# A change to a kernel

A Trainium2 kernel in raw Bass. Each change is traced through the code before it is run; then its result is given, and at the end why.

## The inputs

The reference program's inputs, by name, type and shape:

~~~text
x: float32 [12500, 64]
src: int32 [412500]
dst: int32 [412500]
edge_attr_4: float32 [412500, 4]
L0_gnn_weight: float32 [64, 64]
L1_gnn_Wm1: float32 [132, 64]
L1_gnn_bm1: float32 [64]
L1_gnn_gm1: float32 [64]
L1_gnn_betm1: float32 [64]
L1_gnn_Wm2: float32 [64, 64]
L1_gnn_bm2: float32 [64]
L1_gnn_gm2: float32 [64]
L1_gnn_betm2: float32 [64]
L1_gnn_Wu1: float32 [128, 64]
L1_gnn_bu1: float32 [64]
L1_gnn_gu1: float32 [64]
L1_gnn_betu1: float32 [64]
L1_gnn_Wu2: float32 [64, 64]
L1_gnn_bu2: float32 [64]
L1_gnn_gu2: float32 [64]
L1_gnn_betu2: float32 [64]
~~~

## The kernel

This version passes the check below. Parts that the changes do not touch are left out, as marked.

~~~python
from contextlib import ExitStack
import numpy as np
import concourse.bass as bass
from concourse import mybir
F32 = mybir.dt.float32
BF16 = mybir.dt.bfloat16
I32 = mybir.dt.int32
ALU = mybir.AluOpType
ACT = mybir.ActivationFunctionType
AX = mybir.AxisListType.X
ds = bass.ds
P = 128
N, D, E = 12500, 64, 412500
NCH = -(-N // P)
NC = NCH + 1
NFAKE = NCH * P
NROW = NC * P
# ... lines 18 to 23 left out
REC = 8
TB = 16
NBLK = -(-(COLS + 2 * NC) // TB)
NBLK += NBLK % 2
NT = NBLK * TB
SLOTS = NT * P
NPR = NT // 2
TCOL = -(-NPR // P)
ROW = 68
INVLAM, SQ, LAM, REAL = D, D + 1, D + 2, D + 3
NIT = 7
CPI = NCH // NIT
AGW = D + 1
# ... lines 37 to 41 left out
def build(nc, x, src, dst, attr, w0t, wm1, bm1, gm1, betm1, wm2, bm2, gm2, betm2,
          wu1, bu1, gu1, betu1, wu2, bu2, gu2, betu2, out):
    ctx = ExitStack()
    dram = lambda name, shape, dt: nc.dram_tensor(name, shape, dt, kind="Internal").ap()
    rec_d = dram("rec_d", ((NBLK + 2) * P * TB, REC), F32)
    ids_d = dram("ids_d", (TCOL * P,), I32)
    h0_d = dram("h0_d", (NROW, ROW), F32)
    rows_d = dram("rows_d", (NBLK + 2, P, TB * ROW), F32)
    b_d = dram("b_d", (NROW, D), F32)
    e1_d = dram("e1_d", (NBLK + 2, P, TB * D), F32)
    rec_blk = rec_d.rearrange("(k p t) w -> k p (t w)", p=P, t=TB)
    with ctx:
        def sb(name, shape, dt=F32):
            return ctx.enter_context(nc.sbuf_tensor(name, shape, dt))
        phase_sems = []
        def sem(name):
            s = nc.alloc_semaphore(name)
            phase_sems.append(s)
            return s
        def end_phase():
            nc.all_engine_barrier()
            nc.clear_and_free_semaphores(phase_sems)
            nc.all_engine_barrier()
            phase_sems.clear()
        X = sb("X", [P, NCH, D])
        HA = sb("HA", [P, NC * (D + AGW)])
        HB = HA[:, 0:NC * D]
        AG = HA[:, NC * D:NC * (D + AGW)]
        ids = sb("ids", [1, TCOL * P], I32)
        iota_f = sb("iota_f", [P, P])
        iota_i = sb("iota_i", [P, P], I32)
        iota_b = sb("iota_b", [P, P], BF16)
        ident = sb("ident", [P, P])
        ident_b = sb("ident_b", [P, P], BF16)
# ... lines 76 to 81 stand in the diff
        def take(words, dt=F32):
            a = big[:, top[0]:top[0] + words]
            top[0] += words
            assert top[0] <= BIG, top[0]
            return a if dt == F32 else a.bitcast(dt)
        ps = ctx.enter_context(nc.psum_tensor("ps", [P, 4096], F32))
        passed = {e: nc.alloc_semaphore(f"passed_{e}") for e in ("v", "a", "p", "t", "s")}
        def hold(eng, who, s, value):
            eng.wait_ge(s, value)
            eng.sem_inc(passed[who], 1)
        def chain(eng, s, loop=False):
            k = [0]
            def link(ins):
                k[0] += 1
                ins.then_inc(s, 1)
                eng.wait_ge(s, k[0])
            def done():
                eng.wait_ge(s, k[0])
                eng.sem_inc(s, -k[0])
            return (link, done) if loop else (link, k)
        def chunks_of(eng, t):
            _, c = nc.values_load_multi_w_load_instructions(
# ... lines 104 to 112 stand in the diff
                gp.iota(iota_i[:, :], [[1, P]], base=0, channel_multiplier=0).then_inc(s_p, 1)
                gp.memset(ident[:, :], 0.0).then_inc(s_p, 1)
# ... lines 115 to 120 stand in the diff
                gp.affine_select(out=padrow[:, :], in_=padrow[:, :], compare_op=ALU.is_gt, fill=1.0,
                                 base=N, pattern=[[-P, NCH]], channel_multiplier=-1).then_inc(s_p, 1)
                for n, off in enumerate((-D, 0, D)):
                    gp.affine_select(out=fold[:, :], in_=fold[:, :], compare_op=ALU.not_equal, fill=1.0,
                                     base=off, pattern=[[-1, P]], channel_multiplier=1).then_inc(s_p, 1)
                    gp.wait_ge(s_p, 8 + n)
                gp.memset(HB[:, :], 0.0).then_inc(s_p, 1)
                gp.memset(AG[:, :], 0.0).then_inc(s_p, 1)
            @block.vector
            def _(v):
                v.memset(X[:, :, :], 0.0).then_inc(s_c, 1)
                v.wait_ge(s_p, 10)
# ... lines 133 to 138 stand in the diff
                full = (NCH - 1) * P
                sp.dma_start(X[:, 0:NCH - 1, :], x[0:full, :].rearrange("(c p) d -> p c d", p=P)).then_inc(s_ld, 16)
                sp.dma_start(X[0:N - full, NCH - 1, :], x[full:N, :]).then_inc(s_ld, 16)
                sp.wait_ge(s_ld, 32)
        def layernorm(v, link, mean, var, tmp):
            link(v.tensor_reduce(mean, X[:, :, :], AX, ALU.add))
            link(v.tensor_scalar(mean, mean, 1.0 / D, None, ALU.mult))
            link(v.tensor_tensor(H3, X[:, :, :], bcast(mean, D), ALU.subtract))
            link(v.tensor_tensor(tmp, H3, H3, ALU.mult))
            link(v.tensor_reduce(var, tmp, AX, ALU.add))
            link(v.tensor_scalar(var, var, 1.0 / D, EPS, ALU.mult, ALU.add))
        def refine(v, link, root, of, tmp):
            link(v.reciprocal(tmp, root))
            link(v.tensor_tensor(tmp, tmp, of, ALU.mult))
            link(v.tensor_tensor(root, root, tmp, ALU.add))
            link(v.tensor_scalar(root, root, 0.5, None, ALU.mult))
        def layernorm_end(v, link, var, root, tmp):
            refine(v, link, root, var, tmp)
            link(v.reciprocal(var, root))
            link(v.tensor_tensor(H3, H3, bcast(var, D), ALU.mult))
# ... lines 159 to 176 left out
        ROWS = take(NC * ROW).rearrange("p (c w) -> p c w", w=ROW)
# ... lines 178 to 180 left out
        sv = [take(NC) for _ in range(12)]
        s_v, s_a, s_t, s_w, s_st = (sem(f"n0_{k}") for k in "vatws")
        g_in, g_tr, g_cp, g_mm, g_out = (sem(f"n0g_{k}") for k in ("in", "tr", "cp", "mm", "out"))
        NPAIR = CPI // 2
        M3 = MX.rearrange("p (c d) -> p c d", d=D)
        XN, MN, VA, RT, LP, LM, SE, T1, T2, AT, RC, HN = [a[:, 0:NCH] for a in sv]
        ta, tt, tv = [0], [0], [0]
        with nc.Block() as block:
            @block.sync
            def _(sp):
# ... lines 191 to 194 left out
                sp.dma_start(h0_d.rearrange("(c p) w -> p c w", p=P), ROWS).then_inc(s_st, 16)
                sp.wait_ge(s_st, 48)
            @block.vector
            def _(v):
# ... lines 199 to 208 left out
                with v.Fori(0, NIT) as i:
                    v.tensor_copy(stage, HB[:, ds(i * (CPI * D), CPI * D)]).then_inc(g_in, 1)
# ... lines 211 to 250 left out
            def _(a):
                a.wait_ge(s_v, 7)
                a.activation(RT, VA, ACT.Sqrt).then_inc(s_a, 1)
                with a.Fori(0, NIT) as i:
                    hold(a, "a", g_tr, i + 1)
                    a.activation(hT, ps[:, 0:CPI * D], ACT.Copy).then_inc(g_cp, 1)
                a.wait_ge(s_v, 20)
                a.activation(XN, T1, ACT.Sqrt).then_inc(s_a, 1)
                a.activation(MN, T2, ACT.Sqrt).then_inc(s_a, 1)
# ... lines 260 to 286 left out
        S = AG[:, COLS:COLS + COLS // 2].bitcast(BF16)
# ... lines 288 to 319 left out
        s_v, s_cnt, s_cntd, s_tot, s_mm, s_pool, s_ld, s_bl, s_rk, s_clr, s_blank, s_ids, s_init = (
            sem(f"so_{k}") for k in ("v", "cnt", "cntd", "tot", "mm", "pool", "ld", "bl", "rk", "clr", "blank", "ids", "init"))
        s_cnta, s_over = sem("so_cnta"), sem("so_over")
        s_r, s_p, s_q = (sem(f"so_{k}") for k in ("chain", "pos", "step"))
        att_in = [sem(f"so_att{b}") for b in range(2)]
        st_rdy = [sem(f"so_stage{b}") for b in range(2)]
        scat = [sem(f"so_scatter{b}") for b in range(2)]
        sc_free = [sem(f"so_free{b}") for b in range(2)]
# ... lines 328 to 330 left out
        with nc.Block() as block:
            @block.sync
            def _(sp):
                sp.wait_ge(s_v, 2)
                for t_, a_ in ((s_i, src), (d_i, dst)):
                    sp.dma_start(t_[0:P - 1, :], a_[0:(P - 1) * COLS].rearrange("(p j) -> p j", p=P - 1)).then_inc(s_ld, 16)
                    sp.dma_start(t_[P - 1:P, 0:LASTE], a_[(P - 1) * COLS:E].rearrange("(p j) -> p j", p=1)).then_inc(s_ld, 16)
                sp.wait_ge(s_bl, 4)
                sp.dma_start(rec_d.rearrange("(k p t) w -> p k (t w)", p=P, t=TB),
                             blank.unsqueeze(1).to_broadcast([P, NBLK + 2, TB * REC])).then_inc(s_blank, 16)
                sp.wait_ge(s_v, 11)
                sp.dma_start(ids_d.rearrange("(p c) -> p c", p=P), idc_i).then_inc(s_ld, 16)
                sp.wait_ge(s_ld, 80)
                sp.dma_start(ids[0:1, :], ids_d.rearrange("(a n) -> a n", a=1)).then_inc(s_ld, 16)
                sp.wait_ge(s_ld, 96)
# ... lines 346 to 361 left out
            def _(v):
# ... lines 363 to 373 left out
                v.tensor_scalar(nthr, iota_f[:, 0:NC], -1.0, -0.5, ALU.mult, ALU.add).then_inc(s_clr, 1)
                v.memset(over[:, NC - 1:NC], float(-COLS)).then_inc(s_clr, 1)
                v.wait_ge(s_ld, 64)
# ... lines 377 to 386 left out
                v.tensor_tensor(cnt[:, CD:NC], over[:, CD - 1:NC - 1], over[:, CD:NC], ALU.subtract).then_inc(s_clr, 1)
                v.wait_ge(s_clr, 6)
                v.tensor_scalar(cnt[:, CD:NC], cnt[:, CD:NC], 0.5, None, ALU.mult).then_inc(s_clr, 1)
# ... lines 390 to 405 left out
                for c in range(TCOL):
                    last = v.tensor_scalar(junk[:, c * NC:(c + 1) * NC], incl, tgrid[:, c:c + 1], None,
# ... lines 408 to 411 left out
                with v.Fori(0, NRB) as r:
                    link, done = chain(v, s_r, loop=True)
                    v.tensor_copy(Sblk, S[:, ds(r * RB, RB)]).then_inc(s_p, 1)
                    for q in range(K3):
                        v.memset(pos[q], 0.0).then_inc(s_p, 1)
                    v.wait_ge(s_p, K3 + 1)
                    v.sem_inc(s_p, -K3 - 1)
# ... lines 419 to 448 left out
            def _(t):
                t.wait_ge(s_cntd, 1)
                t.wait_ge(s_pool, 2)
                t.matmul(ps[:, 0:NC], ones[:, :], cnt, start=True, stop=True).then_inc(s_mm, 1)
                t.matmul(ps[:, 512:512 + NC], tri, cnt, start=True, stop=True).then_inc(s_mm, 1)
            @block.scalar
            def _(a):
# ... lines 456 to 464 left out
                def stage_unit(r, u, b, ab):
                    hold(a, "a", sc_free[b], r * (UPR // 2) + u + 1)
                    c0 = u * (2 * UNIT) + b * UNIT
                    a.activation(ix_stage[b], s_i[:, ds(r * RB + c0, UNIT)], ACT.Copy).then_inc(st_rdy[b], 1)
                    a.activation(rec_stage3[b][:, :, 0], SL[:, ds(r * RB + c0, UNIT)], ACT.Copy).then_inc(st_rdy[b], 1)
                    a.activation(rec_stage3[b][:, :, 1], d_i[:, ds(r * RB + c0, UNIT)], ACT.Copy).then_inc(st_rdy[b], 1)
                    a.activation(rec_stage3[b][:, :, 2:6],
                                 attb[ab][:, ds(c0 * 4, UNIT * 4)].rearrange("p (j w) -> p j w", w=4),
                                 ACT.Copy).then_inc(st_rdy[b], 1)
# ... lines 474 to 485 left out
            def _(gp):
                gp.memset(tri, 0.0).then_inc(s_pool, 1)
                gp.wait_ge(s_pool, 1)
                gp.affine_select(out=tri, in_=tri, compare_op=ALU.is_ge, fill=1.0,
                                 base=0, pattern=[[-1, P]], channel_multiplier=1).then_inc(s_pool, 1)
                gp.iota(tgrid_i, [[2, TCOL]], base=0, channel_multiplier=2 * TCOL).then_inc(s_pool, 1)
# ... lines 492 to 494 left out
                def scatter(b, n):
                    hold(gp, "p", st_rdy[b], n * 4 + 4)
                    for j in range(UNIT):
                        gp.indirect_dma_start(rec_d, bass.IndirectOffsetOnAxis(ix_stage[b][:, j:j + 1], 0),
                                              rec_stage[b][:, j * REC:(j + 1) * REC], None).then_inc(scat[b], 16)
# ... lines 500 to 517 left out
        OTP = ps[:, 0:1024].bitcast(BF16)
        XS = ps[:, 1024:2048].rearrange("p (t d) -> p t d", d=D)
        XSF = ps[:, 1024:2048]
        X2 = ps[:, 2048:2048 + 3 * TB]
        RECT = ps[:, 2560:2560 + P]
        E1P = ps[:, 3072:4096]
        class Pass:
            def __init__(self, name, row):
                self.row = row
                self.G = [take(TB * row) for _ in range(2)]
                self.rec = [take(TB * REC) for _ in range(2)]
                self.idx = [take(TB, I32) for _ in range(2)]
                self.O = [take(TB * P // 2, BF16) for _ in range(2)]
                self.OT = take(TB * P // 2, BF16)
                two = lambda k: [sem(f"{name}_{k}{b}") for b in range(2)]
                self.rec_in, self.idx_rdy, self.gath, self.g_free, self.stored, self.oh, self.ot_used = (
                    two(k) for k in ("rec", "idx", "gath", "gfree", "stored", "onehot", "oused"))
                self.ot_done, self.ot_cp, self.xs_done, self.xs_free = (
                    sem(f"{name}_{k}") for k in ("otdone", "otcp", "xsdone", "xsfree"))
        def load_records(sp, q, extra=()):
            for b in range(2):
                sp.dma_start(q.rec[b], rec_blk[b]).then_inc(q.rec_in[b], 16)
            with sp.Fori(0, NBLK // 2) as i:
                for b in range(2):
                    hold(sp, "s", q.oh[b], i + 1)
                    hold(sp, "s", q.idx_rdy[b], i + 1)
                    for e in extra:
                        hold(sp, "s", e[b], i + 1)
                    sp.dma_start(q.rec[b], rec_blk[ds(i * 2 + (2 + b), 1), :, :].rearrange("k p w -> p (k w)")
                                 ).then_inc(q.rec_in[b], 16)
            for b in range(2):
                sp.wait_ge(q.rec_in[b], 16 * (NBLK // 2 + 1))
        def indices(a, q, b, i):
            hold(a, "a", q.rec_in[b], i * 16 + 16)
            a.activation(q.idx[b], q.rec[b].rearrange("p (t w) -> p t w", w=REC)[:, :, 1], ACT.Copy
                         ).then_inc(q.idx_rdy[b], 1)
        def gathers(gp, q, table):
            with gp.Fori(0, NBLK // 2) as i:
                for b in range(2):
                    hold(gp, "p", q.idx_rdy[b], i + 1)
                    hold(gp, "p", q.g_free[b], i + 1)
                    if q.row == ROW:
                        hold(gp, "p", q.stored[b], i * 16 + 1)
                    for t in range(TB):
                        gp.indirect_dma_start(q.G[b][:, t * q.row:(t + 1) * q.row], None, table,
                                              bass.IndirectOffsetOnAxis(q.idx[b][:, t:t + 1], 0)).then_inc(q.gath[b], 16)
        def onehots(v, q, b, i):
            hold(v, "v", q.rec_in[b], i * 16 + 16)
            hold(v, "v", q.ot_used[b], i + 1)
            for t in range(TB):
                last = v.tensor_scalar(q.O[b][:, t * P:(t + 1) * P], iota_b[:, :], q.rec[b][:, t * REC:t * REC + 1],
                                       None, ALU.is_equal)
            last.then_inc(q.oh[b], 1)
        def turn_onehots(t, q, b, i, k):
            hold(t, "t", q.oh[b], i + 1)
            hold(t, "t", q.ot_cp, k + 1)
            for n in range(TB):
                m = t.transpose(OTP[:, n * P:(n + 1) * P], q.O[b][:, n * P:(n + 1) * P], ident_b[:, :])
            m.then_inc(q.ot_done, 1)
            q_used = q.ot_used[b]
            hold(t, "t", q.ot_done, k + 1)
            t.sem_inc(q_used, 1)
        def copy_onehots(a, q, k):
            hold(a, "a", q.ot_done, k + 1)
            hold(a, "a", q.xs_done, k + 1)
            for n in range(2):
                last = a.activation(q.OT[:, n * 1024:(n + 1) * 1024], OTP[:, n * 1024:(n + 1) * 1024], ACT.Copy)
            last.then_inc(q.ot_cp, 1)
        def src_rows(t, q, k, table, squares=None):
            hold(t, "t", q.ot_cp, k + 2)
            hold(t, "t", q.xs_free, k + 1)
            for n in range(TB):
                if n == 0:
                    chunks = chunks_of(t, k * (TB // 2))
                c = chunks[n // 2]
                lhsT = q.OT[:, n * P:(n + 1) * P]
                for s in range(3):
                    m = t.matmul(XSF[:, n * D:(n + 1) * D], lhsT, table[:, ds(c * (3 * D) + s * D, D)],
                                 start=(s == 0), stop=(s == 2))
                if squares is not None:
                    m = t.matmul(X2[:, n * 3:n * 3 + 3], lhsT, squares[:, ds(c * 3, 3)], start=True, stop=True)
# ... lines 599 to 608 stand in the diff
        q2t = take(NC).unsqueeze(2)
        s_v, s_in = sem("t0_v"), sem("t0_in")
        with nc.Block() as block:
            @block.sync
            def _(sp):
                sp.dma_start(R0, h0_d.rearrange("(c p) w -> p c w", p=P)).then_inc(s_in, 16)
                sp.wait_ge(s_in, 16)
            @block.vector
            def _(v):
                link, k = chain(v, s_v)
                v.wait_ge(s_in, 16)
                piece3(v, link, R0[:, :, 0:D], R0t, T0q)
# ... lines 621 to 636 stand in the diff
            link(v.tensor_tensor(w3, w3, w1, ALU.add))
            link(v.tensor_scalar(w3, w3, 1e-15, None, ALU.max))
            link(v.reciprocal(w3, w3))
            link(v.tensor_scalar(r2, x2, -1.0, 1.0, ALU.mult, ALU.add))
            link(v.tensor_tensor(w1, w2, r2, ALU.mult))
            link(v.tensor_tensor(w1, w1, xy, ALU.mult))
            link(v.tensor_tensor(w2, w2, w2, ALU.mult))
            link(v.tensor_tensor(w2, w2, x2, ALU.mult))
            link(v.tensor_tensor(r2, r2, r2, ALU.mult))
            link(v.tensor_tensor(r2, r2, y2, ALU.mult))
            link(v.tensor_tensor(w2, w2, r2, ALU.add))
# ... lines 648 to 724 stand in the diff
                link(v.tensor_scalar(R2, W1, CLIP, None, ALU.min))
                v.wait_ge(s_a, 3)
                link(v.tensor_tensor(W1, W1, W2, ALU.subtract))
                link(v.tensor_tensor(W1, W1, W1, ALU.mult))
                link(v.tensor_scalar(W1, W1, 1.0, None, ALU.add))
                link(v.reciprocal(W1, W1))
                link(v.tensor_tensor(R2, W1, VAL, ALU.mult))
                v.wait_ge(s_t, 1)
                link(v.tensor_scalar(ssq, ps[:, 0:1], 1e-30, None, ALU.max))
                v.wait_ge(s_a, 5)
                refine(v, link, pn, ssq, t2)
                link(v.tensor_scalar(t1, pn, CLIP, None, ALU.min))
                link(v.tensor_copy(ssq, t1))
                v.wait_ge(s_a, 7)
                artanh_finish(v, link, ssq, lp, lm, se, t1, t2, at_)
                link(v.reciprocal(t1, pn))
                link(v.tensor_tensor(t1, t1, at_, ALU.mult))
                link(v.tensor_scalar(R2, R2, t1, None, ALU.mult))
                link(v.tensor_scalar(W1, R2, 0.2, None, ALU.mult))
                link(v.tensor_tensor(R2, R2, W1, ALU.max))
                assert k[0] == 37
                link(v.memset(AG, 0.0))
                v.wait_ge(s_a, 8)
# ... lines 748 to 753 stand in the diff
                a.activation(W2, R2, ACT.Ln, bias=1.0, scale=-1.0).then_inc(s_a, 1)
                a.wait_ge(s_v, 10)
                a.activation(W2, R2, ACT.Square, accum_out=ssq).then_inc(s_a, 1)
                a.wait_ge(s_v, 11)
                a.activation(pn, ssq, ACT.Sqrt).then_inc(s_a, 1)
                a.wait_ge(s_v, 17)
                a.activation(lp, ssq, ACT.Ln, bias=1.0).then_inc(s_a, 1)
                a.activation(lm, ssq, ACT.Ln, bias=1.0, scale=-1.0).then_inc(s_a, 1)
                a.wait_ge(s_v, 37)
                a.activation(R2, R2, ACT.Exp, scale=-1.0).then_inc(s_a, 1)
            @block.tensor
            def _(t):
                t.wait_ge(s_a, 4)
                t.matmul(ps[:, 0:1], ones[:, :], ssq, start=True, stop=True).then_inc(s_t, 1)
        class Sums:
            def __init__(self, name, width):
                self.mm_start = 0
                self.AG2 = take(NC * width)
                self.rec = [take(TB * REC) for _ in range(2)]
                self.O = [take(TB * P) for _ in range(2)]
                two = lambda k: [sem(f"{name}_{k}{b}") for b in range(2)]
                self.inn, self.oh, self.mm, self.freed = (two(k) for k in ("in", "oh", "mm", "free"))
                self.add = sem(f"{name}_add")
        def add_sums(v, q, b, i, k, width, stride, base):
            chunks = chunks_of(v, k * (TB // 2))
            for n in range(TB // 2):
# ... lines 780 to 783 left out
                o = (q.AG2 if n % 2 else AG)[:, ds(chunks[n] * width, width)]
                c0 = base + n // (TB // 4) * 512 + n % (TB // 4) * stride
# ... lines 786 to 793 left out
        G0 = [take(TB * ROW + P - ROW) for _ in range(4)]
        rec4 = [take(TB * REC) for _ in range(4)]
        in4 = [sem(f"u0_in4{g}") for g in range(4)]
        s_clr = sem("u0_clr")
        wl = [take(TB) for _ in range(2)]
        w_in = [sem(f"u0_w{b}") for b in range(2)]
        POOL0 = 5
        def each_block(eng, body):
            with eng.Fori(0, NBLK // 4) as i:
                for g in range(4):
                    body(g, i)
            for g in range(NBLK % 4):
                body(g, NBLK // 4)
        def weighted_onehots(eng, who, g, i, tiles):
# ... lines 808 to 810 left out
            for n in tiles:
                last = eng.tensor_scalar(u0.O[b][:, n * P:(n + 1) * P], iota_f[:, :],
                                         rec4[g][:, n * REC:n * REC + 1], wl[b][:, n:n + 1], ALU.is_equal, ALU.mult)
            last.then_inc(u0.oh[b], 1)
        with nc.Block() as block:
# ... lines 816 to 819 left out
            def _(a):
                def weights(g, i):
                    hold(a, "a", u0.mm[g % 2], i * 4 + (2 + g // 2 * 2))
                    a.activation(wl[g % 2], R2[:, ds(i * (4 * TB) + g * TB, TB)], ACT.Copy).then_inc(w_in[g % 2], 1)
                each_block(a, weights)
            @block.sync
            def _(sp):
                def load(g, i):
                    if not isinstance(i, int) or i:
                        hold(sp, "s", u0.mm[g % 2], i * 4 + g // 2 * 2)
                    k = ds(i * 4 + g, 1)
                    sp.dma_start(G0[g][:, 0:TB * ROW], rows_d[k, :, :].rearrange("k p w -> p (k w)")).then_inc(in4[g], 16)
                    sp.dma_start(rec4[g], rec_blk[k, :, :].rearrange("k p w -> p (k w)")).then_inc(in4[g], 16)
# ... lines 833 to 840 left out
            def _(v):
# ... lines 842 to 846 left out
                for g in range(4):
                    v.memset(G0[g][:, TB * ROW:], 0.0).then_inc(s_clr, 1)
# ... lines 849 to 877 left out
        s_v, s_a = sem("m_v"), sem("m_a")
# ... lines 879 to 927 left out
        s_w, s_wd, s_bd, g_in, g_tr, g_cp, g_mm, g_sp, g_end = (sem(f"n1_{k}") for k in
# ... lines 929 to 931 left out
        with nc.Block() as block:
            @block.sync
            def _(sp):
# ... lines 935 to 939 left out
                sp.dma_start(bm1b, bm1.rearrange("(a n) -> a n", a=1).to_broadcast([P, D])).then_inc(s_wd, 16)
                sp.wait_ge(g_end, 1)
                sp.dma_start(b_d.rearrange("(c p) d -> p c d", p=P),
                             AG[:, 0:NC * D].rearrange("p (c d) -> p c d", d=D)).then_inc(s_bd, 16)
                sp.wait_ge(s_bd, 16)
            @block.vector
            def _(v):
                v.memset(wab, 0.0).then_inc(s_w, 1)
                v.memset(AG[:, NCH * D:NC * D], 0.0).then_inc(s_w, 1)
                v.memset(T1[:, NCH * 3 * D:NC * 3 * D], 0.0).then_inc(s_w, 1)
                v.wait_ge(s_wd, 80)
                with v.Fori(0, NIT) as i:
                    v.tensor_copy(stage, HB[:, ds(i * W, W)]).then_inc(g_in, 1)
                    hold(v, "v", g_mm, i + 1)
                    link, done = chain(v, g_sp, loop=True)
# ... lines 955 to 962 left out
            def _(a):
                with a.Fori(0, NIT) as i:
                    hold(a, "a", g_tr, i + 1)
                    a.activation(hT, ps[:, 0:W], ACT.Copy).then_inc(g_cp, 1)
# ... lines 967 to 987 left out
        s_w, s_wd, s_sum, s_rt, s_rcp, s_bn, e_done, e_cp = (sem(f"l1_{k}") for k in
            ("w", "wd", "sum", "rt", "rcp", "bn", "edone", "ecp"))
        e_st = [sem(f"l1_est{b}") for b in range(2)]
        bn_free = [sem(f"l1_bnfree{b}") for b in range(2)]
        rec_used = [sem(f"l1_recused{b}") for b in range(2)]
        with nc.Block() as block:
# ... lines 994 to 1004 left out
            def _(a):
                for b in range(2):
                    a.sem_inc(e_st[b], 1)
                a.sem_inc(q1.ot_cp, 1)
                indices(a, q1, 0, 0)
                copy_onehots(a, q1, 0)
                def block_of(b, i, k, last=False):
# ... lines 1012 to 1014 left out
                    a.activation(recT, RECT, ACT.Copy).then_inc(s_rcp, 1)
# ... lines 1016 to 1020 left out
                    a.activation(E1[b], E1P, ACT.Copy).then_inc(e_cp, 1)
# ... lines 1022 to 1032 left out
            def _(t):
                for b in range(2):
                    t.sem_inc(q1.ot_used[b], 1)
                t.sem_inc(q1.xs_done, 1)
                t.wait_ge(s_wd, 16 * TB)
                def turn_records(b, k):
                    t.transpose(RECT, q1.rec[b], ident[:, :]).then_inc(s_rt, 1)
# ... lines 1040 to 1049 left out
                def step(b, i, k):
                    hold(t, "t", q1.rec_in[b], i * 16 + 16)
                    turn_records(b, k)
                    turn_onehots(t, q1, 1 - b, i + b, k + 1)
                    first_product(b, k)
                    src_rows(t, q1, k + 1, T1)
# ... lines 1056 to 1064 left out
            def _(v):
                for b in range(2):
                    v.sem_inc(q1.g_free[b], 1)
                    v.sem_inc(bn_free[b], 1)
                v.sem_inc(q1.xs_free, 1)
                v.memset(watt, 0.0).then_inc(s_w, 1)
                def statistics(b, i, k):
                    hold(v, "v", e_cp, k + 1)
                    for h in range(2):
                        last = v.bn_stats(stats[:, ds(k * 12 + 6 * h, 6)], E1[b][:, h * 512:(h + 1) * 512])
                    last.then_inc(s_bn, 1)
                    hold(v, "v", s_bn, k + 1)
                    v.sem_inc(bn_free[b], 1)
                def add_rows(b, i, k):
                    hold(v, "v", q1.gath[b], i * (16 * TB) + 16 * TB)
                    hold(v, "v", q1.xs_done, k + 2)
                    v.tensor_tensor(SUM[b], XSF, q1.G[b], ALU.add).then_inc(s_sum, 1)
                    hold(v, "v", s_sum, k + 1)
                    v.sem_inc(q1.g_free[b], 1)
                    v.sem_inc(q1.xs_free, 1)
# ... lines 1085 to 1100 left out
        def batchnorm_edges(name, gamma, beta, scale, shift, bias=None, pad_of=None):
# ... lines 1102 to 1104 left out
            s_v, s_a, s_t, s_d = (sem(f"{name}_{k}") for k in "vatd")
# ... lines 1106 to 1168 left out
        s_w, s_wd, s_bn = sem("y_w"), sem("y_wd"), sem("y_bn")
        y_z, y_mm, y_free = ([sem(f"y_{k}{b}") for b in range(2)] for k in ("z", "mm", "free"))
        y_in = [sem(f"y_in{g}") for g in range(4)]
# ... lines 1172 to 1174 left out
        with nc.Block() as block:
            @block.sync
            def _(sp):
# ... lines 1178 to 1182 left out
                def load(g, i):
                    hold(sp, "s", y_z[g % 2], i * 2 + (g // 2 - 1))
                    load_e1(sp, g, i * 4 + g, y_in[g])
# ... lines 1186 to 1212 left out
            def _(v):
# ... lines 1214 to 1216 left out
                with v.Fori(0, NBLK // 2) as i:
                    for b in range(2):
                        hold(v, "v", y_mm[b], i + 2)
                        for h in range(2):
                            last = v.bn_stats(stats[:, ds((i * 2 + b) * 12 + 6 * h, 6)],
                                              ps[:, b * 1024 + h * 512:b * 1024 + (h + 1) * 512])
                        last.then_inc(s_bn, 1)
# ... lines 1224 to 1239 left out
        s_v, s_t = sem("v_v"), sem("v_t")
        v_z, v_y, u1_msg = ([sem(f"v_{k}{b}") for b in range(2)] for k in ("z", "y", "msg"))
# ... lines 1242 to 1268 left out
        def plain_onehots(eng, b, tiles):
            for n in tiles:
                last = eng.tensor_scalar(u1.O[b][:, n * P:(n + 1) * P], iota_f[:, :],
                                         u1.rec[b][:, n * REC:n * REC + 1], None, ALU.is_equal)
            last.then_inc(u1.oh[b], 1)
        with nc.Block() as block:
# ... lines 1275 to 1287 left out
            def _(sp):
                def load(b, k):
                    load_e1(sp, b, k, u1.inn[b])
                    sp.dma_start(u1.rec[b], rec_blk[ds(k, 1), :, :].rearrange("k p w -> p (k w)")).then_inc(u1.inn[b], 16)
# ... lines 1292 to 1390 left out
        s_w, s_wd, s_cp, s_bn, s_v, s_a, s_o, s_out = (sem(f"f_{k}") for k in ("w", "wd", "cp", "bn", "v", "a", "o", "out"))
        f_in, f_tr, f_u, f_mm, f_y = (sem(f"f1_{k}") for k in ("in", "tr", "u", "mm", "y"))
        W = CPI * P
        WD = CPI * D
        def node_stats(v, link, Y, mv, gamma, beta, sc, sh, s_act, count):
            for n in range(25):
                last = v.bn_stats(nst[:, n * 6:(n + 1) * 6], Y[:, n * (N // 25):(n + 1) * (N // 25)])
# ... lines 1398 to 1406 left out
        with nc.Block() as block:
# ... lines 1408 to 1416 left out
            def _(v):
                for z in (wu1p, wu2p, colp):
                    v.memset(z, 0.0).then_inc(s_w, 1)
                v.tensor_tensor(AG[:, 0:NC * D], AG[:, 0:NC * D], u1.AG2, ALU.add).then_inc(s_w, 1)
# ... lines 1421 to 1444 left out
            def _(a):
                a.wait_ge(s_wd, 128)
                with a.Fori(0, NIT) as i:
                    hold(a, "a", f_tr, i + 1)
                    a.activation(uT, ps[:, 0:W], ACT.Copy).then_inc(f_u, 1)
# ... lines 1450 to 1453 left out
        f_z, f_mm, f_y = (sem(f"f2_{k}") for k in ("z", "mm", "y"))
        s_v, s_a = sem("f2_v"), sem("f2_a")
# ... lines 1456 to 1478 left out
        f_z, f_tr, f_add = (sem(f"f3_{k}") for k in ("z", "tr", "add"))
# ... lines 1480 to 1529 left out
~~~

## The check

Each version is built for the chip and then run in the instruction-level simulator with its race detector on. The run must end, and the outputs must be finite and agree with the reference within bounds. A version can fail by a data race, a semaphore race, a deadlock, NaN or inf, wrong values, a read of memory that it has not written, or a refusal by the build. The simulator fills memory that was never written with NaN and refuses most reads of bytes that still belong to an earlier tile.

## Change 1, to the kernel above

~~~diff
--- before.py
+++ after.py
@@ -76,6 +76,9 @@
         ones = sb("ones", [P, P])
         fold = sb("fold", [P, P])
         padrow = sb("padrow", [P, NCH])
+        iota_pi = sb("iota_pi", [P, 1], I32)
+        iota_p = sb("iota_p", [P, 1])
+        ones_bc = sb("ones_bc", [P, P], BF16)
         big = sb("big", [P, BIG])
         H3 = HB[:, 0:NCH * D].rearrange("p (c d) -> p c d", d=D)
         top = [0]
@@ -104,9 +107,12 @@
                 ids[0:1, ds(t, 8)], engines=[eng.engine], min_val=0, max_val=NC - 1,
                 skip_runtime_bounds_check_because="ids is clamped to NC - 1 where it is made")
             return c
+        def consume(eng, s, n=1):
+            eng.wait_ge(s, n)
+            eng.sem_inc(s, -n)
         def bcast(a, n):
             return a.unsqueeze(2).to_broadcast([a.shape[0], a.shape[1], n])
-        s_c, s_p, s_ld = sem("c_v"), sem("c_p"), sem("c_ld")
+        s_c, s_p, s_ld, s_ip = sem("c_v"), sem("c_p"), sem("c_ld"), sem("c_ip")
         with nc.Block() as block:
             @block.gpsimd
             def _(gp):
@@ -115,6 +121,7 @@
                 gp.memset(fold[:, :], 0.0).then_inc(s_p, 1)
                 gp.memset(ones[:, :], 1.0).then_inc(s_p, 1)
                 gp.memset(padrow[:, :], 0.0).then_inc(s_p, 1)
+                gp.iota(iota_pi[:, :], [[0, 1]], base=0, channel_multiplier=1).then_inc(s_ip, 1)
                 gp.wait_ge(s_p, 5)
                 gp.affine_select(out=ident[:, :], in_=ident[:, :], compare_op=ALU.not_equal, fill=1.0,
                                  base=0, pattern=[[-1, P]], channel_multiplier=1).then_inc(s_p, 1)
@@ -133,6 +140,8 @@
                 v.tensor_copy(iota_f[:, :], iota_i[:, :]).then_inc(s_c, 1)
                 v.tensor_copy(iota_b[:, :], iota_i[:, :]).then_inc(s_c, 1)
                 v.tensor_copy(ident_b[:, :], ident[:, :]).then_inc(s_c, 1)
+                v.wait_ge(s_ip, 1)
+                v.tensor_copy(iota_p[:, :], iota_pi[:, :]).then_inc(s_c, 1)
             @block.sync
             def _(sp):
                 sp.wait_ge(s_c, 1)
@@ -599,10 +608,11 @@
             m.then_inc(q.xs_done, 1)
         end_phase()
         top[0] = 0
-        T0 = take(NC * 3 * D // 2 + 8, BF16)[:, 0:NC * 3 * D]
-        T0q = T0.rearrange("p (c q d) -> p c q d", q=3, d=D)
-        T2 = take((NC * 3 + 1) // 2, BF16)[:, 0:NC * 3]
-        T2q = T2.rearrange("p (c q d) -> p c q d", q=3, d=1)
+        TW = 3 * D + 4
+        T0 = take(NC * TW // 2, BF16)
+        T0w = T0.rearrange("p (c w) -> p c w", w=TW)
+        T0q = T0w[:, :, 0:3 * D].rearrange("p c (q d) -> p c q d", d=D)
+        T2q = T0w[:, :, 3 * D:3 * D + 3].rearrange("p c (q d) -> p c q d", d=1)
         mark0 = top[0]
         R0 = take(NC * ROW).rearrange("p (c w) -> p c w", w=ROW)
         R0t = AG[:, 0:NC * D].rearrange("p (c d) -> p c d", d=D)
@@ -621,16 +631,38 @@
                 piece3(v, link, R0[:, :, SQ:SQ + 1], q2t, T2q)
         end_phase()
         top[0] = mark0
-        VAL, LAMA = [take(NT) for _ in range(2)]
+        EDG = take(NT * 3)
+        EDG3 = EDG.rearrange("p (n w) -> p n w", w=3)
         mark0 = top[0]
-        q0 = Pass("l0", ROW)
-        prod = HB[:, NT:NT + TB * D]
-        pr = prod.rearrange("p (t d) -> p t d", d=D)
-        R2 = HB[:, 0:NT]
-        xy, x2, y2, w1, w2, w3, r2 = [take(TB) for _ in range(7)]
-        s_e, s_n = sem("l0_e"), sem("l0_norm")
-        def distance_norm(v, out_):
-            link, done = chain(v, s_n, loop=True)
+        XY, X2A = HA[:, 0:NT], HA[:, NT:2 * NT]
+        R2 = HA[:, 0:NT]
+        HT = TB // 2
+        G = [take(TB * ROW) for _ in range(4)]
+        G3 = [g.rearrange("p (t w) -> p t w", w=ROW) for g in G]
+        rec = [take(TB * REC) for _ in range(2)]
+        rec3 = [r.rearrange("p (t w) -> p t w", w=REC) for r in rec]
+        idx = [take(TB, I32) for _ in range(2)]
+        OT = [take(TB * P // 2, BF16) for _ in range(2)]
+        DG = take(TB * P // 2, BF16)
+        DG3 = DG.rearrange("p (t e) -> p t e", e=P)
+        prod = HA[:, 2 * NT:2 * NT + HT * 3 * D]
+        prod4 = prod.rearrange("p (t q d) -> p t q d", q=3, d=D)
+        prod3 = prod.rearrange("p (t w) -> p t w", w=3 * D)
+        BC = ps[:, 0:TB * P]
+        XS = [ps[:, h * 2048:(h + 1) * 2048].rearrange("p (t w) -> p t w", w=256) for h in (1, 0)]
+        two = lambda k: [sem(f"l0_{k}{b}") for b in range(2)]
+        rec_in, rec_seen, rec_free, idx_rdy = two("rec"), two("recseen"), two("recfree"), two("idx")
+        gath, g_rdy, g_free, stored = ([sem(f"l0_{k}{g}") for g in range(4)] for k in ("gath", "grdy", "gfree", "stored"))
+        xs_rdy, xs_free = two("xs"), two("xsfree")
+        s_dg, dg_rdy, bc_rdy, ot_rdy, s_e = (sem(f"l0_{k}") for k in ("spread", "dg", "bc", "ot", "e"))
+        def each_block(eng, body):
+            with eng.Fori(0, NBLK // 4) as i:
+                for g in range(4):
+                    body(g, i, i * 4 + g)
+            for g in range(NBLK % 4):
+                body(g, NBLK // 4, NBLK - NBLK % 4 + g, g == NBLK % 4 - 1, True)
+        def distance_norm(v, xy, x2, y2, w1, w2, w3, r2, out_):
+            link, k = chain(v, s_n)
             link(v.tensor_scalar(w1, xy, -2.0, 1.0, ALU.mult, ALU.add))
             link(v.tensor_tensor(w2, w1, y2, ALU.add))
             link(v.tensor_tensor(w3, x2, y2, ALU.mult))
@@ -648,77 +680,135 @@
             link(v.scalar_tensor_tensor(out=r2, in0=w1, scalar=-2.0, in1=w2, op0=ALU.mult, op1=ALU.add))
             link(v.tensor_tensor(r2, r2, w3, ALU.mult))
             link(v.tensor_tensor(r2, r2, w3, ALU.mult))
-            link(v.tensor_scalar(out_, r2, 1e-35, 1.0, ALU.max, ALU.min))
-            done()
+            v.tensor_scalar(out_, r2, 1e-35, 1.0, ALU.max, ALU.min).then_inc(s_dist, 1)
+            v.wait_ge(s_dist, 1)
         with nc.Block() as block:
             @block.sync
             def _(sp):
-                load_records(sp, q0)
+                for b in range(2):
+                    sp.dma_start(rec[b], rec_blk[b]).then_inc(rec_in[b], 16)
+                def load(g, i, k, *_):
+                    b = g % 2
+                    consume(sp, rec_free[b], 2)
+                    sp.dma_start(rec[b], rec_blk[ds(k + 2, 1), :, :].rearrange("k p w -> p (k w)")
+                                 ).then_inc(rec_in[b], 16)
+                with sp.Fori(0, NBLK // 4) as i:
+                    for g in range(4):
+                        load(g, i, i * 4 + g)
             @block.gpsimd
             def _(gp):
-                gathers(gp, q0, h0_d)
+                for g in range(4):
+                    gp.sem_inc(g_free[g], 1)
+                    gp.sem_inc(stored[g], 16)
+                def gather(g, i, k, *_):
+                    consume(gp, idx_rdy[g % 2])
+                    gp.sem_inc(rec_free[g % 2], 1)
+                    consume(gp, g_free[g])
+                    consume(gp, stored[g], 16)
+                    for t in range(TB):
+                        gp.indirect_dma_start(G[g][:, t * ROW:(t + 1) * ROW], None, h0_d,
+                                              bass.IndirectOffsetOnAxis(idx[g % 2][:, t:t + 1], 0)).then_inc(gath[g], 16)
+                each_block(gp, gather)
             @block.scalar
             def _(a):
+                def indices(b):
+                    consume(a, rec_in[b], 16)
+                    a.sem_inc(rec_seen[b], 1)
+                    a.activation(idx[b], rec3[b][:, :, 1], ACT.Copy).then_inc(idx_rdy[b], 1)
+                def store(g, i, k, last=False, end=False):
+                    hold(a, "a", gath[g], i * (16 * TB) + 16 * TB)
+                    a.sem_inc(g_rdy[g], 1)
+                    a.dma_start(rows_d[ds(k, 1), :, :].rearrange("k p w -> p (k w)"), G[g]).then_inc(stored[g], 16)
+                    if not end:
+                        indices(g % 2)
                 for b in range(2):
-                    a.sem_inc(q0.stored[b], 1)
-                a.sem_inc(q0.ot_cp, 1)
-                indices(a, q0, 0, 0)
-                with a.Fori(0, NBLK // 2) as i:
-                    for b in range(2):
-                        k = i * 2 + b
-                        indices(a, q0, 1 - b, i + b)
-                        copy_onehots(a, q0, k)
-                        hold(a, "a", q0.gath[b], i * (16 * TB) + 16 * TB)
-                        a.dma_start(rows_d[ds(k, 1), :, :].rearrange("k p w -> p (k w)"), q0.G[b]
-                                    ).then_inc(q0.stored[b], 16)
-                for b in range(2):
-                    a.wait_ge(q0.stored[b], 1 + 8 * NBLK)
+                    indices(b)
+                each_block(a, store)
+                for g in range(4):
+                    a.wait_ge(stored[g], 16)
             @block.tensor
             def _(t):
-                for b in range(2):
-                    t.sem_inc(q0.ot_used[b], 1)
-                t.sem_inc(q0.xs_done, 1)
-                with t.Fori(0, NBLK // 2) as i:
-                    for b in range(2):
-                        k = i * 2 + b
-                        turn_onehots(t, q0, b, i, k)
-                        src_rows(t, q0, k, T0, T2)
+                def broadcast():
+                    consume(t, dg_rdy)
+                    for n in range(4):
+                        m = t.matmul(BC[:, n * 512:(n + 1) * 512], ones_bc[:, :], DG[:, n * 512:(n + 1) * 512],
+                                     start=True, stop=True)
+                    m.then_inc(bc_rdy, 1)
+                def rows(h, b, chunks):
+                    for n in range(HT):
+                        m = t.matmul(XS[h][:, n, 0:3 * D + 3], OT[b][:, (h * HT + n) * P:(h * HT + n + 1) * P],
+                                     T0[:, ds(chunks[n // 2] * TW, 3 * D + 3)], start=True, stop=True)
+                    m.then_inc(xs_rdy[h], 1)
+                def step(g, i, k, last=False, end=False):
+                    consume(t, xs_free[1] if last else ot_rdy)
+                    chunks = chunks_of(t, k * HT + HT // 2)
+                    rows(1, g % 2, chunks[0:HT // 2])
+                    if not last:
+                        consume(t, xs_free[0])
+                        rows(0, (g + 1) % 2, chunks[HT // 2:HT])
+                    if not end:
+                        consume(t, xs_free[1])
+                        broadcast()
+                broadcast()
+                consume(t, ot_rdy)
+                rows(0, 0, chunks_of(t, 0)[0:HT // 2])
+                broadcast()
+                each_block(t, step)
             @block.vector
             def _(v):
-                for b in range(2):
-                    v.sem_inc(q0.g_free[b], 1)
-                v.sem_inc(q0.xs_free, 1)
-                onehots(v, q0, 0, 0)
-                with v.Fori(0, NBLK // 2) as i:
-                    for b in range(2):
-                        k = i * 2 + b
-                        G3 = q0.G[b].rearrange("p (t w) -> p t w", w=ROW)
-                        onehots(v, q0, 1 - b, i + b)
-                        hold(v, "v", q0.gath[b], i * (16 * TB) + 16 * TB)
-                        hold(v, "v", q0.xs_done, k + 2)
-                        v.tensor_tensor(pr, XS, G3[:, :, 0:D], ALU.mult).then_inc(s_e, 1)
-                        v.tensor_copy(VAL[:, ds(k * TB, TB)], G3[:, :, REAL]).then_inc(s_e, 1)
-                        v.tensor_copy(y2, G3[:, :, SQ]).then_inc(s_e, 1)
-                        v.tensor_copy(LAMA[:, ds(k * TB, TB)], G3[:, :, LAM]).then_inc(s_e, 1)
-                        v.wait_ge(s_e, 4)
-                        v.sem_inc(q0.g_free[b], 1)
-                        v.tensor_reduce(x2, X2.rearrange("p (t q) -> p t q", q=3), AX, ALU.add
+                v.memset(ones_bc[:, :], 1.0).then_inc(s_e, 1)
+                def spread(b):
+                    consume(v, rec_seen[b])
+                    v.tensor_tensor(DG3, ident_b[:, :].unsqueeze(1).to_broadcast([P, TB, P]),
+                                    bcast(rec3[b][:, :, 0], P), ALU.mult).then_inc(s_dg, 1)
+                    consume(v, s_dg)
+                    v.sem_inc(dg_rdy, 1)
+                    v.sem_inc(rec_free[b], 1)
+                def onehot(b):
+                    consume(v, bc_rdy)
+                    v.tensor_scalar(OT[b], BC, iota_p[:, 0:1], None, ALU.is_equal).then_inc(ot_rdy, 1)
+                def step(g, i, k, last=False, end=False):
+                    if not last:
+                        onehot((g + 1) % 2)
+                    if not end:
+                        spread(g % 2)
+                    for h in range(2):
+                        consume(v, xs_rdy[h])
+                        if h:
+                            v.wait_ge(s_e, 3)
+                        else:
+                            consume(v, g_rdy[g])
+                        v.tensor_tensor(prod4, XS[h][:, :, 0:3 * D].rearrange("p t (q d) -> p t q d", q=3),
+                                        G3[g][:, h * HT:(h + 1) * HT, 0:D].unsqueeze(2).to_broadcast([P, HT, 3, D]),
+                                        ALU.mult).then_inc(s_e, 1)
+                        v.tensor_reduce(X2A[:, ds(k * TB + h * HT, HT)], XS[h][:, :, 3 * D:3 * D + 3], AX, ALU.add
                                         ).then_inc(s_e, 1)
-                        v.tensor_reduce(xy, pr, AX, ALU.add).then_inc(s_e, 1)
-                        v.wait_ge(s_e, 5)
-                        v.sem_inc(q0.xs_free, 1)
-                        v.wait_ge(s_e, 6)
-                        v.sem_inc(s_e, -6)
-                        distance_norm(v, R2[:, ds(k * TB, TB)])
+                        v.wait_ge(s_e, h * 3 + 2)
+                        v.sem_inc(xs_free[h], 1)
+                        v.tensor_reduce(XY[:, ds(k * TB + h * HT, HT)], prod3, AX, ALU.add).then_inc(s_e, 1)
+                    v.tensor_copy(EDG3[:, ds(k * TB, TB), :], G3[g][:, :, SQ:SQ + 3]).then_inc(s_e, 1)
+                    v.wait_ge(s_e, 7)
+                    v.sem_inc(g_free[g], 1)
+                    v.sem_inc(s_e, -7)
+                v.wait_ge(s_e, 1)
+                v.sem_inc(s_e, -1)
+                spread(0)
+                onehot(0)
+                spread(1)
+                each_block(v, step)
         end_phase()
         top[0] = 0
         W1, W2 = take(NT), take(NT)
         top[0] = mark0
+        W3, W4 = take(NT), take(NT)
+        VAL, LAMA = EDG3[:, :, 2], EDG3[:, :, 1]
+        s_n, s_dist = sem("w_norm"), sem("w_dist")
         ssq, pn, lp, lm, se, t1, t2, at_ = [take(1) for _ in range(8)]
         s_v, s_a, s_t = sem("w_v"), sem("w_a"), sem("w_t")
         with nc.Block() as block:
             @block.vector
             def _(v):
+                distance_norm(v, XY, X2A, EDG3[:, :, 0], W1, W2, W3, W4, R2)
                 link, k = chain(v, s_v)
                 v.wait_ge(s_a, 1)
                 refine(v, link, W1, R2, W2)
@@ -748,6 +838,7 @@
                 link(v.tensor_tensor(R2, R2, LAMA, ALU.mult))
             @block.scalar
             def _(a):
+                a.wait_ge(s_dist, 1)
                 a.activation(W1, R2, ACT.Sqrt).then_inc(s_a, 1)
                 a.wait_ge(s_v, 5)
                 a.activation(W1, R2, ACT.Ln, bias=1.0).then_inc(s_a, 1)
~~~

### Trace

1. Hunks in order.
 - Constants: `iota_pi`, `iota_p`, `ones_bc`.
 - `consume` (wait, then subtract) and semaphore `s_ip`.
 - A Pool iota and a vector copy in the first phase.
 - `T0` now has rows of `TW` = 196 bf16, with T2 folded into columns 192..194.
 - `EDG` replaces `VAL`/`LAMA`; `XY`, `X2A`, `R2`, `prod` lie in `HA`.
 - Pass l0 is rewritten: four `G` buffers, `rec`, `idx`, `OT`, `DG`, PSUM `BC` and `XS`, and new semaphores.
 - `distance_norm` moves to phase w, with `W3`, `W4`, `s_n`, `s_dist`.

2. Constants. The new iota increments `s_ip`, so `gp.wait_ge(s_p, 5)` still counts the same five. The vector waits `s_ip` 1 before the copy to `iota_p`. `ones_bc` is set by the vector in l0, and `v.wait_ge(s_e, 1)` precedes the first `spread`, hence the first `dg_rdy`. Every constant is written before its read.

3. Sizes. NCH = 98, NC = 99. COLS is set in a left-out line; taking ceil(E/128) = 3223 gives NBLK = 214, NT = 3424, NBLK//4 = 53, remainder 2. T0 is 99*196/2 = 9702 words. The last read, c = 98, ends at 98*196+195 = 19403 of 19404 elements. Pad column 195 is never read. EDG is 10272 words, so `mark0` = 19974. The l0 buffers add 4352+256+32+2048+1024 = 7712, giving 27686. BIG is in a left-out line, so the assertion cannot be totalled. The named SBUF growth is small.

4. HA overlays. HA has 99*129 = 12771 words. XY is 0..3424, X2A 3424..6848, prod 6848..8384. `R0t` in AG is dead after t0. X2A crosses into AG at 6336, but the AG memset comes after `distance_norm`. X2A also overwrites HB's pad chunk 6272..6336; the printed n1 loop reads 7*14*64 = 6272 words, stopping short of it. Hidden users of that pad cannot be judged.

5. Records. The first two loads fill `rec[0]` and `rec[1]`. Scalar `indices(b)` consumes 16, raises `rec_seen`, and writes `idx`. Pool raises `rec_free` after `idx_rdy` (the scalar's read is done), and the vector raises it after `s_dg` (its read is done). Sync needs both, and neither can increment twice without a new load. Loads: 2+212 = 214, the last of block 213. Indices: 2+212. Spreads: 2+212. Gathers: 214. The counts agree.

6. Is `idx[b]` overwritten while gathers use it? `store` holds `gath[g]` at `i * (16 * TB) + 16 * TB`, all sixteen gathers, before `indices(g % 2)`. For i = 0 that is 256; for the remainder, i = 53, it is 13824. The Trainium skill's DMA page warns that in-flight DMAs sharing a semaphore can satisfy partial waits; here the wait is for the full sum, and the next batch on that g needs `g_free` and `stored`, both later. Closed.

7. `stored[g]`: Pool adds 16 and consumes it itself; the store adds 16, consumed by the next gather on g. The final `a.wait_ge(stored[g], 16)` follows the last `gath[g]`, which follows Pool's last consume, so only the final store can meet it.

8. Tensor against vector at the start. Vector: spread(0), onehot(0) waiting `bc_rdy`, spread(1), step 0. Tensor: broadcast 0, consume `ot_rdy`, rows(0,0) into banks 4..7, broadcast 1 into banks 0..3. onehot(0) has finished reading banks 0..3 because its completion raised `ot_rdy`. Step 0: the vector makes onehot(1), then spreads block 2; tensor consumes `ot_rdy`, and rows(1) writes banks 0..3 after BC is read. `DG` is overwritten only after `bc_rdy` of the previous broadcast.

9. Middle trip k = 100. Tensor loads chunks at 8*100+4: four for the second half of 100 and four for the first half of 101. rows(1) uses OT[0]; rows(0) uses OT[1] after `xs_free[0]`; then `xs_free[1]` precedes broadcast 102. Could onehot(101) overwrite OT[1] still used by block 99? The vector consumed `xs_rdy[1]` of step 99 first, and matmuls complete in order. Closed. `bc_rdy`, `ot_rdy`, `xs_rdy` and `xs_free` hand banks 0..3 and 4..7 from one engine to the other, so no bank is touched by two engines at once.

10. Tail. Step 211 broadcasts 213. Step 212 has end but not last: onehot(1) uses that broadcast, and tensor does rows(1) for 212 and rows(0) for 213. Step 213 is last: tensor consumes `xs_free[1]` left by step 212, which had no broadcast to take it, then rows(1). `ot_rdy`: 214 raised, 1+213 consumed. ids read: up to 213*8+12 = 1716 of 1792. No circular wait: each vector wait on tensor in step k needs tensor work of step k-1, or of step k behind signals already given, and scalar's store k needs no vector step later than k-2.

11. Vector counts. Half 0 makes s_e 1 and 2, waits 2, frees `XS[0]`, and XY makes 3. Half 1 waits 3 before rewriting `prod`, makes 4 and 5, waits 5, and XY makes 6. EDG makes 7, then wait 7 and -7. `G[g]` is freed after its last read, and `stored` guards the outgoing DMA.

12. Semaphore order of `consume`. For `dg_rdy`, `bc_rdy`, `ot_rdy`, `xs_rdy`, `xs_free`, `g_rdy`, `g_free`, `rec_in`, `rec_seen`, `idx_rdy`, the next increment follows a signal that the consumer sends after its subtraction. For instance `ot_rdy` is raised again only after a `bc_rdy` issued after the consume.

13. Arithmetic and legality. DG[p,t,e] = ident*rec, so a ones matmul gives each slot's local row on every partition, exact in bf16 for 0..127. `is_equal` with `iota_p` gives the transposed one-hot. Each matmul has 512 or 195 columns inside one bank (two 256-word slots per bank), each a single start/stop, so cleared written bits lose no sum. `tensor_tensor` has one PSUM input and three free dimensions. Summing three 64-wide products gives the same xy up to rounding. A blank record's field 0 is in left-out lines.

14. Phase w. EDG columns are SQ, LAM, REAL, matching `EDG3[:, :, 0]`, LAMA 1 and VAL 2. R2 aliases XY, but `out_` is written last, after all reads of xy. W1 and W2 take 6848 words over the dead T0; W3 and W4 lie above EDG. Scalar waits `s_dist` before its Sqrt writes W1. `s_v` starts after `distance_norm`, so `k[0] == 37` holds. `XS` is rebound to a list; the printed later passes use `XSF`.

15. No fault is found. The riskiest access is the shared BC/XS[1] banks, closed by `consume(t, xs_free[1])` before `broadcast()` and by `ot_rdy` before rows(1). What remains is the unseen BIG and hidden readers. The forecast is a pass.

Verdict before the run: it passes the check (chance of passing: 77 in 100).

### Result

The version passed the check.

## Why change 1 passed

A near version failed with a data race:

~~~text
PsumBankConflict: PSUM bank conflict (core 0): DVE READ(ps) and the earlier PE WRITE(ps) both use PSUM bank 0, partitions 0-31, and nothing orders them: the earlier instruction is PE instruction #4374 and engine DVE is only synchronized with PE instructions through #4364.
Prior Instruction I-2702 :  PE Matmult out=[dt.float32@ps_set+256:[[4096, 128], [1, 195]]] in=[dt.bfloat16@big_set:R[PE_tmp_2699][[57800, 128], [1, 195]], dt.bfloat16@big_set+52428:[[57800, 128], [1, 128]]] start_tensor_calc=True stop_tensor_calc=True tile_size=(128, 128) tile_position=(0, 0) 
[cut]
~~~

From that version to this one:

~~~diff
--- before.py
+++ after.py
@@ -741,6 +741,5 @@
                     m.then_inc(xs_rdy[h], 1)
                 def step(g, i, k, last=False, end=False):
-                    if not last:
-                        consume(t, ot_rdy)
+                    consume(t, xs_free[1] if last else ot_rdy)
                     chunks = chunks_of(t, k * HT + HT // 2)
                     rows(1, g % 2, chunks[0:HT // 2])
~~~

The weakest place is the last tensor step, k = 213. `XS[1]` is `ps[:, 0:2048]`, banks 0 to 3, which `BC` also uses. In other steps `ot_rdy` guards `rows(1, ...)`: `onehot` comes after the vector's reads of the previous `XS[1]`. With `last`, no `onehot` is made, and step 212 has `end` set, so it skips the `xs_free[1]` consume and broadcast. `consume(t, xs_free[1] if last else ot_rdy)` takes the credit that step 212's vector raises after `v.wait_ge(s_e, h * 3 + 2)` with h = 1, after both its reads of `XS[1]`.

The near version waited only `if not last`, so step 213 could write those banks early. Its message fits: `ps_set+256` is slot 1 of `XS[1]`. From the printed `take` calls, with NT = 3424, `OT[1]` starts at bf16 element 51276; 52428 is 1152 = 9*128 further, so h = 1, n = 1, an odd block. Step 213 is the only odd step whose wait was missing. The DVE read is likely step 212's read of `XS[1]`; the message does not say which instruction it is. The rule, from the message and the Trainium skill's PSUM page, is that two engines on one bank and quadrant need an ordering.

On a chip. No chip run of this version is shown, and a pass in the simulator leaves that open.

The trace in hindsight. The forecast was right. Step 10 decided it: "tensor consumes `xs_free[1]` left by step 212, which had no broadcast to take it".

Step 15 is false for one step in 214: "by `ot_rdy` before rows(1)" holds for steps 0 to 212, while step 213 consumes `xs_free[1]`.

Step 3 left BIG open. The near message's row of 57800 bf16 elements gives 28900 words, above 27686. Its COLS value was inferred; the message's offset 52428 agrees with the NT = 3424 that it gives.

Step 4's 7*14*64 for the n1 loop rested on a `W` set in left-out lines. The pass settles the hidden readers and the blank records for this check only.

To carry over. When a pipelined loop's tail skips a stage, check which semaphore that stage carried for a shared PSUM bank, and that the final write still waits for the previous step's last read of it.
